# Splitting the last weight load by unit, with its own completion semaphore

A Trainium2 kernel in raw Bass, reviewed for correctness before it was run.

## The reference

~~~python
import numpy as np
import jax
import jax.numpy as jnp
def _softmax(x, axis=-1):
    return jax.nn.softmax(x, axis=axis)
def _gelu(x):
    return jax.nn.gelu(x, approximate=True)
def _silu(x):
    return jax.nn.silu(x)
def _sigmoid(x):
    return jax.nn.sigmoid(x)
def _layernorm(x, axis=-1, eps=1e-5):
    m = jnp.mean(x, axis=axis, keepdims=True)
    v = jnp.var(x, axis=axis, keepdims=True)
    return (x - m) / jnp.sqrt(v + eps)
def _scatter_add(tgt, idx, src, axis=0):
    return tgt.at[idx].add(src)
def _segment_sum(src, seg, n):
    return jax.ops.segment_sum(src, seg, n)
kernel_name = 'mk_conv_preact_d1_conv_nchw256_54c41c'
def setup_inputs(seed: int = 0):
    np.random.seed(seed)
    _w = jnp.asarray
    def _rec_inputs():
        import jax
        import jax.numpy as jnp
        _gk = jax.random.key(seed)
        x = -0.0003957 + 1 * jax.random.normal(jax.random.fold_in(_gk, 1), (64, 256, 28, 28), jnp.float32)
        return x
    x = _rec_inputs()
    def _L0_conv_setup():
        import jax, jax.numpy as jnp
        import numpy as np
        from jax import lax
        K = 8
        SCALE = 100.0
        @jax.custom_vjp
        def bin_w(x):
            return jnp.sign(x)
        def _bin_w_fwd(x):
            return (jnp.sign(x), None)
        def _bin_w_bwd(_, g):
            return (g,)
        bin_w.defvjp(_bin_w_fwd, _bin_w_bwd)
        @jax.custom_vjp
        def bin_a(x):
            return jnp.sign(x)
        def _bin_a_fwd(x):
            return (jnp.sign(x), x)
        def _bin_a_bwd(x, g):
            return (g * jnp.clip(2.0 - jnp.abs(2.0 * x), 0.0, None),)
        bin_a.defvjp(_bin_a_fwd, _bin_a_bwd)
        @jax.custom_vjp
        def sdp(m, z, rv):
            return (rv @ z)[0] + m
        def _sdp_fwd(m, z, rv):
            return ((rv @ z)[0] + m, rv)
        def _sdp_bwd(rv, g):
            grad_m = g
            grad_z = rv.T @ g[None, :] * np.sqrt(SCALE)
            return (grad_m, grad_z, jnp.zeros_like(rv))
        sdp.defvjp(_sdp_fwd, _sdp_bwd)
        def _forward(x, M, Z, alpha, rv):
            N = M.size
            m = M.reshape(N)
            z = Z.reshape(K, N)
            A = m * m + jnp.sum(z * z, axis=0) / SCALE
            inv = lax.rsqrt(A)
            m_used = m + lax.stop_gradient(m * inv - m)
            z_used = z + lax.stop_gradient(z * inv - z)
            w = sdp(m_used, z_used, rv)
            bw = bin_w(w).reshape(M.shape)
            ba = bin_a(x)
            out = lax.conv_general_dilated(ba, bw, window_strides=(1, 1), padding=((1, 1), (1, 1)), dimension_numbers=('NCHW', 'OIHW', 'NCHW'))
            return out * alpha
        key = jax.random.key(seed)
        k1, k2, k3, k4, k5 = jax.random.split(key, 5)
        x = jax.random.normal(k1, (64, 256, 28, 28), dtype=jnp.float32)
        M = jax.random.normal(k2, (256, 256, 3, 3), dtype=jnp.float32)
        Z = jax.random.normal(k3, (8, 256, 256, 3, 3), dtype=jnp.float32)
        alpha = jax.random.uniform(k4, (256, 1, 1), dtype=jnp.float32)
        rv = jax.random.normal(k5, (1, 8), dtype=jnp.float32) * np.float32(1.0 / np.sqrt(SCALE))
        return {'x': x, 'M': M, 'Z': Z, 'alpha': alpha, 'rv': rv}
    _L0_conv_all = _L0_conv_setup()
    _L0_conv_in = {k: v for k, v in _L0_conv_all.items() if k in ('M', 'Z', 'alpha', 'rv', )}
    del _L0_conv_all
    return {
        "x": x,
        "L0_conv_M": _L0_conv_in["M"],
        "L0_conv_Z": _L0_conv_in["Z"],
        "L0_conv_alpha": _L0_conv_in["alpha"],
        "L0_conv_rv": _L0_conv_in["rv"],
    }
def reference(x, L0_conv_M, L0_conv_Z, L0_conv_alpha, L0_conv_rv):
    import jax
    import jax.numpy as jnp
    def _L0_conv_ref(x, M, Z, alpha, rv):
        import jax, jax.numpy as jnp
        import numpy as np
        from jax import lax
        K = 8
        SCALE = 100.0
        @jax.custom_vjp
        def bin_w(x):
            return jnp.sign(x)
        def _bin_w_fwd(x):
            return (jnp.sign(x), None)
        def _bin_w_bwd(_, g):
            return (g,)
        bin_w.defvjp(_bin_w_fwd, _bin_w_bwd)
        @jax.custom_vjp
        def bin_a(x):
            return jnp.sign(x)
        def _bin_a_fwd(x):
            return (jnp.sign(x), x)
        def _bin_a_bwd(x, g):
            return (g * jnp.clip(2.0 - jnp.abs(2.0 * x), 0.0, None),)
        bin_a.defvjp(_bin_a_fwd, _bin_a_bwd)
        @jax.custom_vjp
        def sdp(m, z, rv):
            return (rv @ z)[0] + m
        def _sdp_fwd(m, z, rv):
            return ((rv @ z)[0] + m, rv)
        def _sdp_bwd(rv, g):
            grad_m = g
            grad_z = rv.T @ g[None, :] * np.sqrt(SCALE)
            return (grad_m, grad_z, jnp.zeros_like(rv))
        sdp.defvjp(_sdp_fwd, _sdp_bwd)
        def _forward(x, M, Z, alpha, rv):
            N = M.size
            m = M.reshape(N)
            z = Z.reshape(K, N)
            A = m * m + jnp.sum(z * z, axis=0) / SCALE
            inv = lax.rsqrt(A)
            m_used = m + lax.stop_gradient(m * inv - m)
            z_used = z + lax.stop_gradient(z * inv - z)
            w = sdp(m_used, z_used, rv)
            bw = bin_w(w).reshape(M.shape)
            ba = bin_a(x)
            out = lax.conv_general_dilated(ba, bw, window_strides=(1, 1), padding=((1, 1), (1, 1)), dimension_numbers=('NCHW', 'OIHW', 'NCHW'))
            return out * alpha
        return _forward(x, M, Z, alpha, rv)
    def _gn(v, G=32, eps=1e-5):
        B_, C_, H_, W_ = v.shape
        g = v.reshape(B_, G, C_ // G, H_, W_)
        m = jnp.mean(g, axis=(2, 3, 4), keepdims=True)
        s = jnp.var(g, axis=(2, 3, 4), keepdims=True)
        return ((g - m) / jnp.sqrt(s + eps)).reshape(v.shape)
    def _ln_c(v, eps=1e-6):
        m = jnp.mean(v, axis=1, keepdims=True)
        s = jnp.var(v, axis=1, keepdims=True)
        return (v - m) / jnp.sqrt(s + eps)
    def _ln_t(v, eps=1e-5):
        m = jnp.mean(v, axis=-1, keepdims=True)
        s = jnp.var(v, axis=-1, keepdims=True)
        return (v - m) / jnp.sqrt(s + eps)
    def _to_tokens(v):
        B_, C_, H_, W_ = v.shape
        return v.reshape(B_, C_, H_ * W_).transpose(0, 2, 1)
    def _from_tokens(t, like):
        B_, C_, H_, W_ = like.shape
        return t.transpose(0, 2, 1).reshape(B_, C_, H_, W_)
    x = x + _L0_conv_ref(_gn(x), L0_conv_M, L0_conv_Z, L0_conv_alpha, L0_conv_rv)
    return x
_drawn_inputs = setup_inputs
def setup_inputs(seed=0):
    import zlib
    import numpy as np
    out = dict(_drawn_inputs(seed))
    spreads = {}
    factors = {}
    for name, (base, spread) in spreads.items():
        noise = np.random.default_rng([zlib.crc32(name.encode()), seed]).standard_normal(out[name].shape)
        drawn = base * np.exp(spread * noise) if base else spread * noise
        out[name] = jnp.asarray(drawn.astype(out[name].dtype))
    for name, factor in factors.items():
        out[name] = (out[name] * factor).astype(out[name].dtype)
    return out
~~~

## The kernel before

This version passed the check below.

Parts that the change does not touch are left out, as marked.

~~~python
from contextlib import ExitStack
import concourse.bass as bass
from concourse import mybir
P = 128
ALU = mybir.AluOpType
ACT = mybir.ActivationFunctionType
BF16 = mybir.dt.bfloat16
F32 = mybir.dt.float32
F32R = mybir.dt.float32r
I32 = mybir.dt.int32
I16 = mybir.dt.int16
U16 = mybir.dt.uint16
GROUPS = 32
GN_EPS = 1e-5
Z_SCALE = 100.0
PACK = 4095
FRACTION = 65536.0
TRI = 3
BODY = 4
TOP_ROWS = 17
SPLIT = 14
STAT_LEAD = 2
OWN_SLOTS = 4
ZR = 3
MR = 2
QR = 4
ACT_DRAWS = 3
def conv_preact(nc, x, M, Z, alpha, rv, out):
    N, C, H, W = x.shape
    K, CO, CI, KH, KW = Z.shape
    HALVES = C // P
    assert H == W and HALVES == 2 and CO == C and CI == C and KH == 3 and KW == 3
    TRIPLES = N // TRI
    BODIES = TRIPLES // BODY
    assert N % TRI == 1 and TRIPLES % BODY == 1 and BODIES > 3 and BODY % 2 == 0
    assert SPLIT * P < PACK / 2 and 9 * C - SPLIT * P < PACK / 2 and 9 * C * (PACK + 1) < 2 ** 24
    PIX = H * W
    HALF_PIX = PIX // 2
    PITCH = W + 1
    SPAN = H * PITCH
    TILES = TRI + 2
    TOP_PIX = TOP_ROWS * PITCH - 1
    MIDDLE = TOP_ROWS * PITCH
    REST = SPAN - 1 - MIDDLE
    HALF_SPAN = SPAN // 2
    SIDE_PIX = (REST // 2 + 1, REST // 2 - 1)
    assert REST % 4 == 2 and HALF_SPAN % PITCH == 0 and TOP_PIX % 2 == 0 and TRI * SIDE_PIX[0] <= 512 and TOP_PIX <= 512
    SLOTS = TRI * BODY
    SIGNS = (H + 2) * PITCH + 2
    TAPS = KH * KW
    CB = 32
    CW = CB * TAPS
    UNITS = HALVES * CI // CB
    LOADS = UNITS // 2
    PARTS = P // CB
    GROUP_UNITS = UNITS // HALVES
    CPG = C // GROUPS
    BLOCK = 32
    assert BLOCK % CPG == 0 and TRI * 4 <= BLOCK
    BUILD_AT = GROUP_UNITS // 2
    TAP_ROUNDS = 3
    QUAD = 32
    ROW_ORDER = (1, 0, 2)
    KQ = P // QUAD
    assert K // KQ == 2 and TAPS == 9
    CONST_STEPS = 2 * 4 + 3 + 1 + 1 + KQ
    DONE_EARLY = UNITS - 2
    PRODUCTS = HALVES * TAPS
    Z_FLOATS = ZR * K * 2 * CW
    X_FLOATS = max(SLOTS * HALVES * PIX, OWN_SLOTS * HALVES * PIX + Z_FLOATS)
    x_v = x.rearrange("n (h p) a b -> n p h (a b)", p=P)
    out_v = out.rearrange("n (h p) a b -> n p h (a b)", p=P)
    z_v = Z.rearrange("(q k) (h j o) i a b -> q h o k j (i a b)", k=KQ, j=KQ, o=QUAD)
    m_v = M.rearrange("o i a b -> o (i a b)")
    alpha_v = alpha.rearrange("(h p) a b -> h p (a b)", p=P)
    with ExitStack() as ctx:
        def sb(name, shape, dt):
            return ctx.enter_context(nc.sbuf_tensor(name, shape, dt))
        def psum(name, shape, dt):
            return ctx.enter_context(nc.psum_tensor(name, shape, dt))
        def sem(name):
            return ctx.enter_context(nc.semaphore(name))
        x_flat = sb("x_sb", [P, X_FLOATS], F32)
        signs = sb("signs", [P, 2 * TRI, HALVES, SIGNS], F32R)
        wts = sb("wts", [P, HALVES, TAPS, P], F32R)
        m_sb = sb("m_sb", [P, ZR, 2 * CW], F32)
        m_sq = sb("m_sq", [P, MR, 2 * CW], F32)
        part = sb("part", [P, TILES, 512], I32)
        whole = sb("whole", [P, 2, TRI, SPAN], I32)
# ... lines 90 to 94 left out
        hundredth = sb("hundredth", [P, QUAD], F32)
        select = sb("select", [P, KQ, QUAD], F32)
        mix = sb("mix", [P, K // KQ, QUAD], F32)
        unread = sb("unread", [P, 2, PIX], BF16)
        bn = sb("bn", [P, TRI, 4, 6], F32)
# ... lines 100 to 104 left out
        mean_sq = sb("mean_sq", [P, BODY, TRI, 2], F32)
        var = sb("var", [P, BODY, TRI, 2], F32)
        var_eps = sb("var_eps", [P, BODY, TRI, 2], F32)
        rstd = sb("rstd", [P, BODY, TRI, 2], F32)
        shift = sb("shift", [P, BODY, TRI, 2], F32)
        x_sb = x_flat[:, 0:SLOTS * HALVES * PIX].rearrange("p (s h f) -> p s h f", h=HALVES, f=PIX)
        z_sb = x_flat[:, OWN_SLOTS * HALVES * PIX:OWN_SLOTS * HALVES * PIX + Z_FLOATS].rearrange(
            "p (r q j f) -> p r q j f", r=ZR, q=K // KQ, j=KQ)
        z_sq = whole[:].bitcast(F32).rearrange("p r t f -> p (r t f)")[:, 0:2 * K * CW].rearrange(
            "p (k f) -> p k f", k=K)
        low_flat = low[:].rearrange("p r t f -> p (r t f)")
        inv = low_flat[:, 0:QR * CW].rearrange("p (r f) -> p r f", r=QR)
        w = low_flat[:, QR * CW:2 * QR * CW].rearrange("p (r f) -> p r f", r=QR)
        w_sign = low_flat[:, 2 * QR * CW:2 * QR * CW + HALVES * PARTS * CW].bitcast(BF16).rearrange(
            "p (c h f) -> p c h f", c=HALVES, h=HALVES)
        conv_ps = [psum(f"conv_ps{i}", [P, 512], F32) for i in range(TILES)]
        wt_ps = [psum(f"wt_ps{i}", [P, 512], F32) for i in range(3)]
        q_ps = [conv_ps[2], conv_ps[3], conv_ps[4], wt_ps[0]]
        a_ps = wt_ps[1:3]
        taps_ps = [conv_ps[1], conv_ps[1], conv_ps[1], conv_ps[2], conv_ps[3], wt_ps[1]]
        rv_loaded = sem("rv_loaded")
        alpha_loaded = sem("alpha_loaded")
        part_loaded = [[sem(f"part_loaded{p}_{i}") for i in range(ZR)] for p in range(K // KQ)]
        x_loaded = [sem(f"x_loaded{i}") for i in range(SLOTS)]
        stored = [sem(f"stored{i}") for i in range(SLOTS)]
        const_step = sem("const_step")
        borders_zero = sem("borders_zero")
        mix_step = sem("mix_step")
        z_squares_done = sem("z_squares_done")
        dve_squares_done = sem("dve_squares_done")
        m_squares_done = sem("m_squares_done")
        q_done = sem("q_done")
        a_first_done = sem("a_first_done")
        a_done = sem("a_done")
        a_full = sem("a_full")
        inv_done = sem("inv_done")
        w_done = sem("w_done")
        w_sign_done = sem("w_sign_done")
        taps_done = sem("taps_done")
        act_wts_done = sem("act_wts_done")
        dve_wts_done = sem("dve_wts_done")
        act_sums_done = sem("act_sums_done")
        dve_sums_done = sem("dve_sums_done")
        bn_step = sem("bn_step")
        grp_step = sem("grp_step")
        grp_done = sem("grp_done")
        var_step = sem("var_step")
        var_done = sem("var_done")
        rstd_done = sem("rstd_done")
        shift_done = sem("shift_done")
        signs_done = sem("signs_done")
        first_done = sem("first_done")
        rest_done = sem("rest_done")
        part_done = sem("part_done")
        whole_done = sem("whole_done")
        low_done = sem("low_done")
        out_done = sem("out_done")
        rows_done = sem("rows_done")
        def loaded(c, p):
            return part_loaded[p][c % ZR], 16 * (KQ + 1 - p) * (c // ZR + 1)
        def part_number(c, p, u=0):
            return 2 * c + p + 1 + (u if c == LOADS - 1 and p == 1 else 0)
        ALONE = (0, 1, 5)
        def alone(n):
            return len([i for i in ALONE if i < n]) if isinstance(n, int) else len(ALONE)
        def need(eng, s, value):
            if not (isinstance(value, int) and value <= 0):
                eng.wait_ge(s, value)
        def bodies(eng, body):
            body(0, BODY, True, False)
            with eng.Fori(1, BODIES - 1, 1) as r:
                body(r, BODY, False, False)
            body(BODIES - 1, BODY, False, True)
        def width(t, last):
            return 1 if last and t == BODY + 1 else 0 if last and t > BODY + 1 else TRI
        def slot_of(t, j):
            return (TRI * t + j) % SLOTS
        def laps(t, j):
            return (TRI * t + j) // SLOTS
        def columns(b):
            return TOP_PIX if b < TRI else TRI * SIDE_PIX[b - TRI] if b < TILES else HALF_SPAN
        END, ONE = BODY, BODY + 1
        FIRST = tuple(TILES + i for i in range(2 * TRI))
        LAST = tuple((END, b) for b in FIRST) + ((ONE, TILES), (ONE, TILES + 1))
        BEFORE = (TRIPLES - 1) * TRI * HALVES
        def first_tile(k):
            return 0 if isinstance(k, int) and k <= 0 else k * TILES + 1
        LAST_TILE = first_tile(TRIPLES - 1)
        def bank(b):
            return (b + 1) % TILES
        def tile_ahead(t, i, first):
            return FIRST[-1 - i] if first and t == 1 else TILES - 1 - i
        def flat_tile(v, b):
            return v if b < TRI or b >= TILES else v.rearrange("p (j f) -> p j f", j=TRI)
        def image_tile(v, b, skip=0, drop=0):
            if b < TRI:
                return v[:, b, skip:TOP_PIX - drop]
            if b >= TILES:
                j, half = divmod(b - TILES, 2)
                return v[:, j, half * HALF_SPAN + skip:(half + 1) * HALF_SPAN - drop]
            start = MIDDLE + (0, SIDE_PIX[0])[b - TRI]
            return v[:, :, start + skip:start + SIDE_PIX[b - TRI] - drop]
        def sums_of_tile(b, at, skip, drop):
            if b < TRI or b >= TILES:
                return conv_ps[at][:, skip:columns(b) - drop]
            v = conv_ps[at][:, 0:columns(b)].rearrange("p (j f) -> p j f", j=TRI)
            return v[:, :, skip:SIDE_PIX[b - TRI] - drop]
        block = ctx.enter_context(nc.Block())
        @block.sync
        def _(sp):
            def load_weights(c):
                b, h = divmod(c, HALVES)
                need(sp, q_done, 2 * (c - ZR + 1))
                need(sp, z_squares_done, 2 * (c - ZR + 1))
                need(sp, dve_squares_done, 2 * (c - ZR + 1))
                need(sp, m_squares_done, c - ZR + 1)
                cols = slice(b * 2 * CW, (b + 1) * 2 * CW)
                for kq in range(K // KQ):
                    for j in range(KQ):
                        sp.dma_start(z_sb[:, c % ZR, kq, j], z_v[kq, h, :, :, j, cols]
                                     ).then_inc(part_loaded[kq][c % ZR], 16)
                    if kq == 0:
                        sp.dma_start(m_sb[:, c % ZR], m_v[h * P:(h + 1) * P, cols]
                                     ).then_inc(part_loaded[kq][c % ZR], 16)
            def load(r, t, j, first):
                if not (first and laps(t, j) == 0):
                    sp.wait_ge(stored[slot_of(t, j)], (r + laps(t, j)) * 16)
                sp.dma_start(x_sb[:, slot_of(t, j)], x_v[r * SLOTS + TRI * t + j]).then_inc(x_loaded[slot_of(t, j)], 16)
            def store(r, t, j):
                sp.wait_ge(out_done, (r * SLOTS + TRI * t + j + 1) * HALVES)
                sp.dma_start(out_v[r * SLOTS + TRI * t + j], x_sb[:, slot_of(t, j)]).then_inc(stored[slot_of(t, j)], 16)
            for c in range(LOADS):
                load_weights(c)
                if c == 1:
                    load(0, 0, 0, True)
            for i in range(1, SLOTS):
                if i == OWN_SLOTS:
                    sp.wait_ge(q_done, UNITS)
                    sp.wait_ge(z_squares_done, part_number(LOADS - 1, 1, 1))
                    sp.wait_ge(dve_squares_done, part_number(LOADS - 1, 1, 1))
                load(0, i // TRI, i % TRI, True)
                if i == TRI:
                    for h in range(HALVES):
                        sp.dma_start(alpha_sb[:, h:h + 1], alpha_v[h]).then_inc(alpha_loaded, 16)
            def body(r, count, first, last):
                for t in range(count):
                    store(r, t, 0)
                    store(r, t, 1)
                    if width(t + BODY, last) > 0:
                        load(r, t + BODY, 0, first)
                    store(r, t, 2)
                    for j in range(1, width(t + BODY, last)):
                        load(r, t + BODY, j, first)
            bodies(sp, body)
            def store_rows(t, j, r0, r1):
                n = (BODIES - 1) * SLOTS + TRI * t + j
                sp.dma_start(out_v[n][:, :, r0 * W:r1 * W],
                             x_sb[:, slot_of(t, j), :, r0 * W:r1 * W]).then_inc(stored[slot_of(t, j)], 16)
            for j in range(TRI):
                sp.wait_ge(out_done, BEFORE + (j + 1) * HALVES)
                store_rows(END, j, 0, H)
            sp.wait_ge(rows_done, HALVES)
            store_rows(ONE, 0, 0, H // 2)
            sp.wait_ge(out_done, N * HALVES)
            store_rows(ONE, 0, H // 2, H)
            for n in range(SLOTS):
                sp.wait_ge(stored[n], 16 * (len(range(n, N, SLOTS)) + (1 if n == slot_of(ONE, 0) else 0)))
        @block.tensor
        def _(pe):
            def q_sums(c, p):
                pe.wait_ge(*loaded(c, p))
                for u in range(2):
                    unit, cols = 2 * c + u, slice(u * CW, (u + 1) * CW)
                    if p == 0:
                        need(pe, w_done, unit - 3)
                    for j in range(KQ):
                        mm = pe.matmul(q_ps[unit % 4][j * QUAD:(j + 1) * QUAD, 0:CW], mix[:, p],
                                       z_sb[:, c % ZR, p, j, cols], start=p == 0, stop=p == 1)
                    if p == 1:
                        mm.then_inc(q_done, 1)
                if p == 0:
                    for u in range(2):
                        for j in range(KQ):
                            pe.matmul(q_ps[(2 * c + u) % 4][j * QUAD:(j + 1) * QUAD, 0:CW],
                                      one[:, j * QUAD:(j + 1) * QUAD], m_sb[:, c % ZR, u * CW:(u + 1) * CW],
                                      start=False, stop=False)
            def a_sums(c, p):
                for u in range(2):
                    unit = 2 * c + u
                    pe.wait_ge(z_squares_done, part_number(c, p, u))
                    pe.wait_ge(dve_squares_done, part_number(c, p, u))
                    if p == 0:
                        need(pe, a_full, unit - 1)
                    for j in range(KQ):
                        mm = pe.matmul(a_ps[u][j * QUAD:(j + 1) * QUAD, 0:CW], hundredth[:],
                                       z_sq[:, p * KQ + j, u * CW:(u + 1) * CW], start=p == 0, stop=p == 1)
                    if p == 1:
                        mm.then_inc(a_done, 1)
                    elif u == 1:
                        mm.then_inc(a_first_done, 1)
            def pack(n, h):
                ch, g = divmod(n, TAP_ROUNDS)
                v = w_sign[:, ch, h].rearrange("p (i t) -> p t i", t=TAPS)
                for t in range(KW):
                    tap = ROW_ORDER[g] * KW + t
                    o = taps_ps[n][:, t * P:(t + 1) * P]
                    if h == 0:
                        pe.matmul(o, v[:, tap, :], ident[:, 0], start=t == 0, stop=False, skip_group_check=True)
                    else:
                        pe.matmul(o, v[:, tap, :], ident[:, 1], start=False, stop=False, skip_group_check=True)
                        mm = pe.matmul(o, v[:, tap, :], ident[:, 2], start=False, stop=True, skip_group_check=True)
# ... lines 316 to 325 left out
            def products(t, b, at, n0, n1):
                for n in range(n0, n1):
                    ch, place = divmod(n, TAPS)
                    row, kw = divmod(place, KW)
                    kh = ROW_ORDER[row]
                    skip = W if kh == 0 and (b < TRI or b >= TILES and (b - TILES) % 2 == 0) else 0
                    drop = W if kh == KH - 1 and (b == TRI + 1 or b >= TILES and (b - TILES) % 2 == 1) else 0
                    shift_by = kh * PITCH + kw
                    e = image_tile(signs[:, t % 2 * TRI:(t % 2 + 1) * TRI, ch, shift_by:shift_by + SPAN], b, skip,
                                   drop)
                    mm = pe.matmul(sums_of_tile(b, at, skip, drop), wts[:, ch, kh * KW + kw], e, start=n == 0,
                                   stop=n == PRODUCTS - 1, skip_group_check=True)
                return mm
            def first_products(t, b, at, images, number, begun=0):
                need(pe, low_done, number - TILES + 1)
                if begun < TAPS:
                    pe.wait_ge(signs_done, images * HALVES - 1)
                    products(t, b, at, begun, TAPS)
                pe.wait_ge(signs_done, images * HALVES)
                products(t, b, at, TAPS, SPLIT).then_inc(first_done, 1)
            def rest_products(t, b, at, number):
                pe.wait_ge(part_done, number + 1)
                products(t, b, at, SPLIT, PRODUCTS).then_inc(rest_done, 1)
            pe.wait_ge(const_step, CONST_STEPS)
            pe.wait_ge(mix_step, K)
            for c in range(LOADS):
                for p in range(K // KQ):
                    q_sums(c, p)
                    a_sums(c, p)
                if BUILD_AT <= c < BUILD_AT + TAP_ROUNDS:
                    pack_early(c - BUILD_AT)
            pe.wait_ge(act_wts_done, 1)
            pe.wait_ge(dve_wts_done, 2)
            pe.wait_ge(signs_done, 1)
            products(0, FIRST[0], 0, 0, TAPS)
            pe.wait_ge(w_done, DONE_EARLY)
            pe.wait_ge(w_sign_done, DONE_EARLY)
            pack(TAP_ROUNDS, 0)
            pack(TAP_ROUNDS + 1, 0)
            pe.wait_ge(a_full, UNITS - 1)
            pack(TAP_ROUNDS + 2, 0)
            pe.wait_ge(w_sign_done, UNITS)
            for n in range(TAP_ROUNDS, HALVES * TAP_ROUNDS):
                pack(n, 1)
            products(0, FIRST[1], 1, 0, TAPS)
            def first_triple():
                pe.wait_ge(act_wts_done, 3)
                first_products(0, FIRST[0], 0, 1, 0, TAPS)
                first_products(0, FIRST[1], 1, 1, 1, TAPS)
                pe.wait_ge(act_wts_done, 4)
                rest_products(0, FIRST[0], 0, 0)
                rest_products(0, FIRST[1], 1, 1)
# ... lines 378 to 381 left out
            def body(r, count, first, last):
                for t in range(count):
                    k = r * BODY + t
                    if first and t == 0:
                        first_triple()
                        continue
                    for b in range(TILES):
                        number = first_tile(k) + b
                        first_products(t, b, bank(b), k * TRI + min(b + 1, TRI), number)
                        if b == 0:
                            rest_products(t - 1, tile_ahead(t, 0, first), bank(TILES - 1), number - 1)
                        else:
                            rest_products(t, b - 1, bank(b - 1), number - 1)
            bodies(pe, body)
            for i, (t, b) in enumerate(LAST):
                images = N if t == ONE else N - TRI + (b - TILES) // 2
                first_products(t, b, bank(i), images, LAST_TILE + i)
                t, b = LAST[i - 1] if i > 0 else (END - 1, TILES - 1)
                rest_products(t, b, bank(i - 1), LAST_TILE + i - 1)
            rest_products(ONE, TILES + 1, bank(len(LAST) - 1), LAST_TILE + len(LAST) - 1)
        @block.scalar
        def _(act):
            act.dma_start(rv_sb[:], rv.to_broadcast([P, K])).then_inc(rv_loaded, 16)
            def part_squares(c, p, c0=0, c1=2 * CW):
                act.wait_ge(*loaded(c, p))
                if p == 0:
                    need(act, a_first_done, c)
                else:
                    need(act, a_done, 2 * c)
                nc.scalar.activation(z_sq[:, p * KQ:p * KQ + ACT_DRAWS, c0:c1], z_sb[:, c % ZR, p, 0:ACT_DRAWS, c0:c1],
                                     ACT.Square).then_inc(z_squares_done, 1)
            def unit_inv(c):
                act.wait_ge(a_full, c + 1)
                need(act, w_done, c - QR + 1)
                nc.scalar.activation(inv[:, c % QR], m_sq[:, c // 2 % MR, c % 2 * CW:(c % 2 + 1) * CW],
                                     ACT.Abs_reciprocal_sqrt).then_inc(inv_done, 1)
            def unit_sign(c):
                act.wait_ge(w_done, c + 1)
                b, h = divmod(c // 2, HALVES)
                ch, slot = divmod(b * 2 + c % 2, PARTS)
                nc.scalar.activation(w_sign[:, ch, h, slot * CW:(slot + 1) * CW], w[:, c % QR],
                                     ACT.Sign).then_inc(w_sign_done, 1)
            def copy_taps(n):
                ch, g = divmod(n, TAP_ROUNDS)
                act.wait_ge(taps_done, n + 1)
                nt = TAPS // TAP_ROUNDS
                g = ROW_ORDER[g]
                nc.scalar.activation(wts[:, ch, g * nt:(g + 1) * nt].rearrange("p t o -> p (t o)"),
                                     taps_ps[n][:, 0:nt * P], ACT.Copy).then_inc(act_wts_done, 1)
            def sums(r, t, j, block=None):
                block = t % BODY if block is None else block
                act.wait_ge(x_loaded[slot_of(t, j)], (r + laps(t, j) + 1) * 16)
                n = r * SLOTS + TRI * t + j
                need(act, act_sums_done, (n - alone(n)) * 2)
                x0 = x_sb[:, slot_of(t, j), 0]
                nc.scalar.activation(unread[:, 0], x0, ACT.Copy, scale=1.0 / PIX,
# ... lines 438 to 440 left out
            def deviation(g, t, j0, j1):
                act.wait_ge(var_done, g + 1)
                nc.scalar.activation(rstd[:, t % BODY, j0:j1], var_eps[:, t % BODY, j0:j1],
                                     ACT.Abs_reciprocal_sqrt).then_inc(rstd_done, 1)
            def half_signs(k, g, t, j, h):
                act.wait_ge(shift_done, g + 1)
                need(act, rest_done, first_tile(k - 1))
                o = signs[:, t % 2 * TRI + j, h, PITCH:(H + 1) * PITCH].rearrange(
                    "p (a b) -> p a b", b=PITCH)[:, :, 1:W + 1]
# ... lines 450 to 455 left out
            def fraction(b, at, number):
                act.wait_ge(first_done, number + 1)
                need(act, whole_done, number - TILES + 1)
                nc.scalar.activation(part[:, at, 0:columns(b)], conv_ps[at][:, 0:columns(b)], ACT.Copy,
                                     scale=-FRACTION / PACK, bias=FRACTION / 2).then_inc(part_done, 1)
            for c in range(LOADS - 1):
                part_squares(c, 0)
                if c >= 1:
# ... lines 464 to 468 left out
                if c >= 1:
                    unit_sign(2 * c - 2)
                    unit_sign(2 * c - 1)
                if c == LOADS - 4:
                    deviation(0, 0, 0, 1)
                    act.wait_ge(borders_zero, 3)
                if c == LOADS - 3:
                    half_signs(0, 0, 0, 0, 0)
                if c == LOADS - 2:
                    half_signs(0, 0, 0, 0, 1)
            part_squares(LOADS - 1, 0)
            unit_inv(UNITS - 4)
            unit_inv(UNITS - 3)
            part_squares(LOADS - 1, 1, 0, CW)
            part_squares(LOADS - 1, 1, CW, 2 * CW)
            unit_sign(UNITS - 4)
            unit_inv(UNITS - 2)
# ... lines 486 to 539 left out
            def body(r, count, first, last):
                for t in range(count):
                    k = r * BODY + t
                    if first and t == 0:
                        first_triple()
                        continue
                    if first and t == 1:
                        second_triple()
                        continue
                    if first and t == 2:
                        third_triple()
                        continue
                    later, then = width(t + STAT_LEAD, last), width(t + 1, last)
                    for b in range(TILES):
# ... lines 554 to 558 left out
                        if 2 <= b < 2 + then:
                            image_signs(k + 1, k + 3, t + 1, b - 2)
            bodies(act, body)
            for i, (t, b) in enumerate(LAST):
                fraction(b, bank(i), LAST_TILE + i)
# ... lines 564 to 568 left out
        def _(pool):
# ... lines 570 to 574 left out
            after(nc.gpsimd.memset(select[:], 0.0))
            for k in range(KQ):
                after(nc.gpsimd.affine_select(out=select[:, k], in_=select[:, k], compare_op=ALU.not_equal, fill=1.0,
                                              base=-k, pattern=[[-KQ, QUAD]], channel_multiplier=1))
            after(nc.gpsimd.memset(one[:], 0.0))
            after(nc.gpsimd.affine_select(out=one[:], in_=one[:], compare_op=ALU.not_equal, fill=1.0, base=0,
                                          pattern=[[-1, P]], channel_multiplier=1))
            after(nc.gpsimd.memset(hundredth[:], 1.0 / Z_SCALE))
            after(nc.gpsimd.affine_select(out=hundredth[:], in_=hundredth[:], compare_op=ALU.is_ge, fill=0.0, base=0,
                                          pattern=[[-KQ, QUAD]], channel_multiplier=1))
            after(nc.gpsimd.affine_select(out=hundredth[:], in_=hundredth[:], compare_op=ALU.is_ge, fill=0.0,
                                          base=KQ - 1, pattern=[[KQ, QUAD]], channel_multiplier=-1))
            for k, value in enumerate((1.0, PACK + 1.0, -1.0)):
                after(nc.gpsimd.memset(ident[:, k], 0.0))
# ... lines 589 to 596 left out
            def variance(g, t, j0, j1, spot=None):
                pool.wait_ge(grp_done, g + 1)
                v = slice(j0, j1)
                spot = t % BODY if spot is None else spot
                mean = grp[:, spot, v, 0:4:2]
                nc.gpsimd.tensor_tensor(mean_sq[:, t % BODY, v], mean, mean, ALU.mult).then_inc(var_step, 1)
                pool.wait_ge(var_step, g * 2 + 1)
                nc.gpsimd.tensor_tensor(var[:, t % BODY, v], grp[:, spot, v, 1:4:2], mean_sq[:, t % BODY, v],
                                        ALU.subtract).then_inc(var_step, 1)
            for i in range(TRI):
                variance(i, 0, i, i + 1, BODY + i)
            def body(r, count, first, last):
                for t in range(count):
                    if width(t + 1, last) > 0:
                        variance(r * BODY + t + 3, t + 1, 0, width(t + 1, last))
            bodies(pool, body)
            variance(TRIPLES + 2, ONE, 0, 1)
        @block.vector
        def _(dve):
            dve.wait_ge(rv_loaded, 16)
            dve.wait_ge(const_step, 1 + KQ)
            for kq in range(K // KQ):
                nc.vector.tensor_scalar(mix[:, kq], select[:, 0], rv_sb[:, kq * KQ:kq * KQ + 1], None,
                                        ALU.mult).then_inc(mix_step, 1)
            for k in range(1, KQ):
                for kq in range(K // KQ):
                    dve.wait_ge(mix_step, (k - 1) * (K // KQ) + kq + 1)
                    nc.vector.scalar_tensor_tensor(out=mix[:, kq], in0=select[:, k],
                                                   scalar=rv_sb[:, kq * KQ + k:kq * KQ + k + 1], in1=mix[:, kq],
                                                   op0=ALU.mult, op1=ALU.add).then_inc(mix_step, 1)
            def part_squares(c, p, c0=0, c1=2 * CW):
                dve.wait_ge(*loaded(c, p))
                if p == 0:
                    need(dve, a_first_done, c)
                else:
                    need(dve, a_done, 2 * c)
                z = z_sb[:, c % ZR, p, ACT_DRAWS:KQ, c0:c1]
                nc.vector.tensor_tensor(z_sq[:, p * KQ + ACT_DRAWS:(p + 1) * KQ, c0:c1], z, z,
                                        ALU.mult).then_inc(dve_squares_done, 1)
            def m_squares(c):
                need(dve, inv_done, 2 * (c - MR + 1))
                nc.vector.tensor_tensor(m_sq[:, c % MR], m_sb[:, c % ZR], m_sb[:, c % ZR],
                                        ALU.mult).then_inc(m_squares_done, 1)
            def unit_a_sum(c):
                dve.wait_ge(a_done, c + 1)
                dve.wait_ge(m_squares_done, c // 2 + 1)
                m = m_sq[:, c // 2 % MR, c % 2 * CW:(c % 2 + 1) * CW]
                nc.vector.tensor_tensor(m, a_ps[c % 2][:, 0:CW], m, ALU.add).then_inc(a_full, 1)
            def unit_w(c):
                dve.wait_ge(inv_done, c + 1)
                dve.wait_ge(q_done, c + 1)
                need(dve, w_sign_done, c - QR + 1)
                nc.vector.tensor_tensor(w[:, c % QR], q_ps[c % 4][:, 0:CW], inv[:, c % QR],
                                        ALU.mult).then_inc(w_done, 1)
            def copy_taps(n):
# ... lines 652 to 657 left out
            def steps(n):
                return alone(n) * 6 + (n - alone(n)) * 3
            def stats_of_both(i, q0, q1):
                dve.wait_ge(x_loaded[i], 16)
# ... lines 662 to 684 left out
            def half_sums(r, t, j, block=None):
                c = chan[:, t % BODY if block is None else block, j]
                n = steps(r * SLOTS + TRI * t + j)
                nc.vector.bn_aggr(c[:, 2:4], bn[:, j, 0:2].rearrange("p c k -> p (c k)")).then_inc(bn_step, 1)
# ... lines 689 to 699 left out
            def group_turn(g, t, images, block=None):
                need(dve, act_sums_done, (images - alone(images)) * 2)
                dve.wait_ge(dve_sums_done, images)
                nc.vector.transpose(by_value[:, t % 2], chan[:, t % BODY if block is None else block].rearrange("p j k -> p (j k)")
                                    ).then_inc(grp_step, 1)
            def group_add(g, t):
# ... lines 706 to 712 left out
            def group_back(g, t, spot=None):
                spot = t % BODY if spot is None else spot
                dve.wait_ge(grp_step, g * 3 + 3)
                nc.vector.transpose(grp[:, spot].rearrange("p (g c) k -> p g (c k)", c=CPG // 4),
                                    group_mean[:, t % 2].unsqueeze(2).to_broadcast([P, BLOCK // CPG, CPG])
                                    ).then_inc(grp_done, 1)
            def negative_mean(g, t, j0, j1, spot=None):
                spot = t % BODY if spot is None else spot
                dve.wait_ge(rstd_done, g + 1)
                nc.vector.scalar_tensor_tensor(out=shift[:, t % BODY, j0:j1], in0=grp[:, spot, j0:j1, 0:4:2],
                                               scalar=-1.0, in1=rstd[:, t % BODY, j0:j1], op0=ALU.mult,
                                               op1=ALU.mult).then_inc(shift_done, 1)
            def high(v):
                return v.bitcast(I16)[..., 1::2]
            def high_sum(k, t, b, at, number):
                dve.wait_ge(rest_done, number + 1)
# ... lines 729 to 752 left out
            def group_steps(g, t, images, spot, block=None):
# ... lines 754 to 756 left out
                group_back(g, t, spot)
            for c in range(LOADS - 1):
                part_squares(c, 0)
                m_squares(c)
# ... lines 761 to 768 left out
                if c == 3:
                    sums_of_both(0)
                    group_steps(0, 0, 1, BODY)
                if c == LOADS - 4:
                    bounded(0, 0, 0, 1)
                unit_a_sum(2 * c)
                unit_a_sum(2 * c + 1)
                if c == LOADS - 4:
                    negative_mean(0, 0, 0, 1, BODY)
            part_squares(LOADS - 1, 0)
            m_squares(LOADS - 1)
            unit_w(UNITS - 4)
            unit_w(UNITS - 3)
            part_squares(LOADS - 1, 1, 0, CW)
            part_squares(LOADS - 1, 1, CW, 2 * CW)
            copy_taps(2)
            unit_a_sum(UNITS - 2)
# ... lines 786 to 842 left out
            def body(r, count, first, last):
                for t in range(count):
                    k = r * BODY + t
                    if first and t == 0:
                        first_triple()
                        continue
# ... lines 849 to 853 left out
                    for b in range(TILES):
                        if b == 0:
                            group_turn(k + 3, t + 1, k * TRI + TRI + then)
                        if b == 1:
                            group_back(k + 3, t + 1)
                        if b >= 2 and b - 2 < later and b > 2:
                            sums(r, t + STAT_LEAD, b - 2, lambda: tile_sums(k, t, b - 2, bank(b - 2), start + b - 2))
                        elif b >= 2:
                            tile_sums(k, t, b - 2, bank(b - 2), start + b - 2)
                        elif b == 0 and later > 0:
                            sums(r, t + STAT_LEAD, 0, lambda: tile_sums(k - 1, t - 1, TILES - 2, bank(TILES - 2),
                                                                        start - 2))
                        else:
                            tile_sums(k - 1, t - 1, TILES - 2 + b, bank(TILES - 2 + b), start + b - 2)
                        if 1 <= b < 1 + TRI:
# ... lines 869 to 886 left out
            for i, (t, b) in enumerate(LAST):
# ... lines 888 to 895 left out
                if half == 0:
                    outputs(t, j, end, rows_done if t == ONE else None, 0, H // 2)
                else:
                    outputs(t, j, end, out_done, H // 2, H)
_INS = ['x', 'L0_conv_M', 'L0_conv_Z', 'L0_conv_alpha', 'L0_conv_rv']
def kernel(**inputs):
# ... lines 902 to 907 left out
    for name in _INS:
        a = _np.ascontiguousarray(inputs[name])
        arrays[f"in_{name}_dram"] = a
        args.append(nc.dram_tensor(f"in_{name}_dram", a.shape, _mybir.dt.from_np(a.dtype), kind="ExternalInput").ap())
    args.append(nc.dram_tensor("out_0_dram", inputs["x"].shape, _mybir.dt.float32, kind="ExternalOutput").ap())
    conv_preact(nc, *args)
    r = _run(nc, [arrays], core_ids=[0])
    return r.results[0]["out_0_dram"]
~~~

## The change

The last part of the Z weights is fetched as two sets of four DMAs, one per unit of `CW` columns, instead of four DMAs that cover both units. The second set reports on a new semaphore, `last_unit_loaded`, and `loaded(c, p, u)` gives each consumer the semaphore and count for the unit it needs. The tensor, scalar and vector engines can then start the first unit's sums and squares while the second unit is still on its way, which shortens the tail of the weight build before the convolution starts.

~~~diff
--- before.py
+++ after.py
@@ -124,8 +124,9 @@
         taps_ps = [conv_ps[1], conv_ps[1], conv_ps[1], conv_ps[2], conv_ps[3], wt_ps[1]]
         rv_loaded = sem("rv_loaded")
         alpha_loaded = sem("alpha_loaded")
         part_loaded = [[sem(f"part_loaded{p}_{i}") for i in range(ZR)] for p in range(K // KQ)]
+        last_unit_loaded = sem("last_unit_loaded")
         x_loaded = [sem(f"x_loaded{i}") for i in range(SLOTS)]
         stored = [sem(f"stored{i}") for i in range(SLOTS)]
         const_step = sem("const_step")
         borders_zero = sem("borders_zero")
@@ -159,9 +160,11 @@
         whole_done = sem("whole_done")
         low_done = sem("low_done")
         out_done = sem("out_done")
         rows_done = sem("rows_done")
-        def loaded(c, p):
+        def loaded(c, p, u=0):
+            if c == LOADS - 1 and p == 1 and u == 1:
+                return last_unit_loaded, 16 * KQ
             return part_loaded[p][c % ZR], 16 * (KQ + 1 - p) * (c // ZR + 1)
         def part_number(c, p, u=0):
             return 2 * c + p + 1 + (u if c == LOADS - 1 and p == 1 else 0)
         ALONE = (0, 1, 5)
@@ -219,8 +222,15 @@
                 need(sp, dve_squares_done, 2 * (c - ZR + 1))
                 need(sp, m_squares_done, c - ZR + 1)
                 cols = slice(b * 2 * CW, (b + 1) * 2 * CW)
                 for kq in range(K // KQ):
+                    if c == LOADS - 1 and kq == 1:
+                        for u in range(2):
+                            for j in range(KQ):
+                                sp.dma_start(z_sb[:, c % ZR, kq, j, u * CW:(u + 1) * CW],
+                                             z_v[kq, h, :, :, j, (2 * b + u) * CW:(2 * b + u + 1) * CW]
+                                             ).then_inc(last_unit_loaded if u == 1 else part_loaded[kq][c % ZR], 16)
+                        break
                     for j in range(KQ):
                         sp.dma_start(z_sb[:, c % ZR, kq, j], z_v[kq, h, :, :, j, cols]
                                      ).then_inc(part_loaded[kq][c % ZR], 16)
                     if kq == 0:
@@ -271,11 +281,11 @@
                 sp.wait_ge(stored[n], 16 * (len(range(n, N, SLOTS)) + (1 if n == slot_of(ONE, 0) else 0)))
         @block.tensor
         def _(pe):
             def q_sums(c, p):
-                pe.wait_ge(*loaded(c, p))
                 for u in range(2):
                     unit, cols = 2 * c + u, slice(u * CW, (u + 1) * CW)
+                    pe.wait_ge(*loaded(c, p, u))
                     if p == 0:
                         need(pe, w_done, unit - 3)
                     for j in range(KQ):
                         mm = pe.matmul(q_ps[unit % 4][j * QUAD:(j + 1) * QUAD, 0:CW], mix[:, p],
@@ -348,11 +358,12 @@
                 products(t, b, at, SPLIT, PRODUCTS).then_inc(rest_done, 1)
             pe.wait_ge(const_step, CONST_STEPS)
             pe.wait_ge(mix_step, K)
             for c in range(LOADS):
-                for p in range(K // KQ):
-                    q_sums(c, p)
-                    a_sums(c, p)
+                q_sums(c, 0)
+                a_sums(c, 0)
+                q_sums(c, 1)
+                a_sums(c, 1)
                 if BUILD_AT <= c < BUILD_AT + TAP_ROUNDS:
                     pack_early(c - BUILD_AT)
             pe.wait_ge(act_wts_done, 1)
             pe.wait_ge(dve_wts_done, 2)
@@ -402,9 +413,9 @@
         @block.scalar
         def _(act):
             act.dma_start(rv_sb[:], rv.to_broadcast([P, K])).then_inc(rv_loaded, 16)
             def part_squares(c, p, c0=0, c1=2 * CW):
-                act.wait_ge(*loaded(c, p))
+                act.wait_ge(*loaded(c, p, c0 // CW))
                 if p == 0:
                     need(act, a_first_done, c)
                 else:
                     need(act, a_done, 2 * c)
@@ -624,9 +635,9 @@
                     nc.vector.scalar_tensor_tensor(out=mix[:, kq], in0=select[:, k],
                                                    scalar=rv_sb[:, kq * KQ + k:kq * KQ + k + 1], in1=mix[:, kq],
                                                    op0=ALU.mult, op1=ALU.add).then_inc(mix_step, 1)
             def part_squares(c, p, c0=0, c1=2 * CW):
-                dve.wait_ge(*loaded(c, p))
+                dve.wait_ge(*loaded(c, p, c0 // CW))
                 if p == 0:
                     need(dve, a_first_done, c)
                 else:
                     need(dve, a_done, 2 * c)
~~~

## The check

The check is the build for the chip, then a run in the instruction-level simulator with its race detector on. The run must end, and the outputs must be finite and agree with the reference within bounds. The ways it can end:

A. it passes
B. a data race: two accesses to the same memory (SBUF, PSUM or DRAM) that nothing orders, a PSUM bank conflict among them
C. a semaphore race: a wait that different increments can meet, or an increment or clear that is not ordered with a wait and can change what the wait sees
D. deadlock or hang: instructions wait on each other for ever, whether the build finds the cycle, the simulator stops, or the run times out
E. NaN or inf turns up in an output or on the way
F. wrong values: finite, but they differ from the reference by more than the check allows
G. a read of memory that was never written or still holds another tile's data, or an access out of bounds
H. the build refuses the kernel: no space, an operand or instruction that the hardware rules do not allow, or a check of the builder such as low-precision accumulation
I. the chip stops the program with an error

## The review, before the run

Constants: `KQ` = 4, `K // KQ` = 2, `CW` = 288, `UNITS` = 16, `LOADS` = 8, `ZR` = 3. The special case is c = 7, p = 1, slot 7 % 3 = 1.

**Semaphore counts.** `part_loaded[1][1]` receives loads 1, 4 and 7. Loads 1 and 4 add four DMAs of 16 each. Load 7 now adds only its four u = 0 DMAs, again 64, so the total is 192. `loaded(7, 1, 0)` asks for 16 * 4 * 3 = 192, which only full arrival meets. `last_unit_loaded` receives four DMAs and is waited on at `16 * KQ` = 64. For p = 0, the five DMAs (four Z, one M) and their count are untouched. The `break` leaves the `kq` loop at its last trip, and the M load belongs to `kq == 0`, so nothing is skipped.

**Early increments on a reused semaphore.** Load 7 shares its semaphore with load 4. Before issuing, SP waits for `q_done` >= 10, `z_squares_done` >= 10 and `dve_squares_done` >= 10. PE now waits once per unit, but its u = 1 wait for load 4 still precedes the matmul that raises `q_done` to 10. All load-4 waits have therefore passed before load 7 can increment.

**Addresses.** The source is `(2 * b + u) * CW` onward with b = 3, ending at 8 * 288 = 2304 = 256 * 9, in bounds. The destination `u * CW:(u + 1) * CW` matches the columns the old wide DMA gave each unit. The [128, 288] against [32, 4, 288] shapes keep the relation of the old [128, 576] against [32, 4, 576]. Runs are 1152 bytes.

**Reads while the second half is in flight.** This is the place that deserves the least trust. ACT's u = 0 square reads draws 0 to 2 with a row step of 576, and u = 1 DMAs write the gaps between those rows. The bytes are disjoint: 0:288 against 288:576 in each draw. The old code already interleaved this way. ACT wrote the second half of `z_sq` while PE read the first, and `store_rows` read half the rows of an image while DVE could write the rest. That version passed, so a strided footprint alone raises no report.

**Each consumer of the second half.**
- PE moved the wait inside the unit loop: `pe.wait_ge(*loaded(c, p, u))`, before any matmul on those columns.
- ACT and DVE use `c0 // CW`. Load 7 is called with `0, CW` and `CW, 2 * CW`, which gives u = 0 and 1. Full-width calls occur for c < 7 or p = 0, where `loaded` ignores u.
- `m_squares` follows `part_squares(c, 0)`, whose wait covers M.

**Slot reuse.** Z overlays x slots from `OWN_SLOTS` on. SP holds those loads for `q_done` >= 16 and both square counts at `part_number(7, 1, 1)` = 17. Increments are 14 for c < 7, one for (7, 0), then two, so 17 includes the u = 1 reads. `q_done` = 15 no longer implies the whole load landed. Its consumer `unit_w(14)` touches only PSUM, `inv` and `w`.

**PSUM.** Unit 14 uses `conv_ps[4]` and unit 15 uses `wt_ps[0]`; start/stop flags and the guards `w_done`, `a_full` are unchanged. The unrolled PE loop emits the same order as before.

**Deadlock.** SP issues all eight DMAs without a wait between them, and no consumer must progress for the second set to be issued. PE finishes u = 0, then waits only on a DMA. ACT and DVE need `a_done` >= 14 from load 6, as before.

**Build and numerics.** There is one more semaphore and no new SBUF. The arithmetic and accumulation order are identical.

Chances: A 94%, B 2%, C 1%, D 1%, E 0.3%, F 0.7%, G 0.4%, H 0.5%, I 0.1%.

Forecast: A

## The result

The version passed the check. It also gave the right result on a Trainium2 chip.

## An earlier try

An earlier version of this change failed with a semaphore race:

~~~text
SemaphoreRace: Activation (I-2804) waits for semaphore $106 part_loaded1_1 >= 192, which can be met by SP (I-141) (incremented it to 144), SP (I-142) (incremented it to 160), SP (I-143) (incremented it to 176), SP (I-144) (incremented it to 192) and also by SP (I-145) (incremented it to 208), SP (I-146) (incremented it to 224), SP (I-147) (incremented it to 240), SP (I-148) (incremented it to 256): on hardware the wait may pass after either.
~~~

From that version to this one:

~~~diff
--- before.py
+++ after.py
@@ -119,18 +119,19 @@
             "p (c h f) -> p c h f", c=HALVES, h=HALVES)
         conv_ps = [psum(f"conv_ps{i}", [P, 512], F32) for i in range(TILES)]
         wt_ps = [psum(f"wt_ps{i}", [P, 512], F32) for i in range(3)]
         q_ps = [conv_ps[2], conv_ps[3], conv_ps[4], wt_ps[0]]
         a_ps = wt_ps[1:3]
         taps_ps = [conv_ps[1], conv_ps[1], conv_ps[1], conv_ps[2], conv_ps[3], wt_ps[1]]
         rv_loaded = sem("rv_loaded")
         alpha_loaded = sem("alpha_loaded")
         part_loaded = [[sem(f"part_loaded{p}_{i}") for i in range(ZR)] for p in range(K // KQ)]
+        last_unit_loaded = sem("last_unit_loaded")
         x_loaded = [sem(f"x_loaded{i}") for i in range(SLOTS)]
         stored = [sem(f"stored{i}") for i in range(SLOTS)]
         const_step = sem("const_step")
         borders_zero = sem("borders_zero")
         mix_step = sem("mix_step")
         z_squares_done = sem("z_squares_done")
         dve_squares_done = sem("dve_squares_done")
         m_squares_done = sem("m_squares_done")
         q_done = sem("q_done")
@@ -155,20 +156,21 @@
         signs_done = sem("signs_done")
         first_done = sem("first_done")
         rest_done = sem("rest_done")
         part_done = sem("part_done")
         whole_done = sem("whole_done")
         low_done = sem("low_done")
         out_done = sem("out_done")
         rows_done = sem("rows_done")
         def loaded(c, p, u=0):
-            late = 16 * KQ * u if c == LOADS - 1 and p == 1 else 0
-            return part_loaded[p][c % ZR], 16 * (KQ + 1 - p) * (c // ZR + 1) + late
+            if c == LOADS - 1 and p == 1 and u == 1:
+                return last_unit_loaded, 16 * KQ
+            return part_loaded[p][c % ZR], 16 * (KQ + 1 - p) * (c // ZR + 1)
         def part_number(c, p, u=0):
             return 2 * c + p + 1 + (u if c == LOADS - 1 and p == 1 else 0)
         ALONE = (0, 1, 5)
         def alone(n):
             return len([i for i in ALONE if i < n]) if isinstance(n, int) else len(ALONE)
         def need(eng, s, value):
             if not (isinstance(value, int) and value <= 0):
                 eng.wait_ge(s, value)
         def bodies(eng, body):
@@ -220,19 +222,19 @@
                 need(sp, dve_squares_done, 2 * (c - ZR + 1))
                 need(sp, m_squares_done, c - ZR + 1)
                 cols = slice(b * 2 * CW, (b + 1) * 2 * CW)
                 for kq in range(K // KQ):
                     if c == LOADS - 1 and kq == 1:
                         for u in range(2):
                             for j in range(KQ):
                                 sp.dma_start(z_sb[:, c % ZR, kq, j, u * CW:(u + 1) * CW],
                                              z_v[kq, h, :, :, j, (2 * b + u) * CW:(2 * b + u + 1) * CW]
-                                             ).then_inc(part_loaded[kq][c % ZR], 16)
+                                             ).then_inc(last_unit_loaded if u == 1 else part_loaded[kq][c % ZR], 16)
                         break
                     for j in range(KQ):
                         sp.dma_start(z_sb[:, c % ZR, kq, j], z_v[kq, h, :, :, j, cols]
                                      ).then_inc(part_loaded[kq][c % ZR], 16)
                     if kq == 0:
                         sp.dma_start(m_sb[:, c % ZR], m_v[h * P:(h + 1) * P, cols]
                                      ).then_inc(part_loaded[kq][c % ZR], 16)
             def load(r, t, j, first):
                 if not (first and laps(t, j) == 0):
~~~

## Which parts matter

Each of these was run through the same check:

- the change without its part at lines 223 to 223 (from `for j in range(KQ):`) of the kernel before: deadlocked ("DeadlockException: Deadlock detected! / simulate(): machine quiescent with 33 timeline(s) still parked — deadlock: /   core 0 I-152: parked on SemWait { wait: SyncWait { sync_type: semaphore, id: 139, ant_name: Some("q_done"), wait_mode: sem_ge_imm, wait_value: Some(16), wait_reg: None }, receive_overhead_ns: 0 }")
- the change without its part at lines 275 to 278 (from `pe.wait_ge(*loaded(c, p))`) of the kernel before: failed with a data race ("RaceCondition: Single-core race (core 0) / READ(x_sb) without proper synchronization with prior op WRITE(x_sb) that updates last_unit_loaded to 16, but this READ only waited on last_unit_loaded >= 0. The prior op is SDMA packets on HWDGE queue of SP (qSPDynamicHW) engines 0,1,2,3,4,5,6,7,8,9,10,11,12,13,14,15 (#73 on engine 0). / Prior Instruction I-145 :  SP DMACopy out=[dt.float32@x_sb_set+13472:[[20096, 128], [1, 1], [1, 288]]] in=[dt.float32@in_L0_conv_Z_dram_set+2656224:[[2304, 32], [589824, 4], [1, 288]]] queue=qSPDynamicHW mode=Copy oob_is_err=Tru")
- the change without its part at lines 406 to 628 (from `act.wait_ge(*loaded(c, p))`) of the kernel before: failed with a data race ("RaceCondition: Single-core race (core 0) / READ(x_sb) without proper synchronization with prior op WRITE(x_sb) that updates last_unit_loaded to 16, but this READ only waited on last_unit_loaded >= 0. The prior op is SDMA packets on HWDGE queue of SP (qSPDynamicHW) engines 0,1,2,3,4,5,6,7,8,9,10,11,12,13,14,15 (#73 on engine 0). / Prior Instruction I-145 :  SP DMACopy out=[dt.float32@x_sb_set+13472:[[20096, 128], [1, 1], [1, 288]]] in=[dt.float32@in_L0_conv_Z_dram_set+2656224:[[2304, 32], [589824, 4], [1, 288]]] queue=qSPDynamicHW mode=Copy oob_is_err=Tru")

## Why

The change holds because each wait on the last Z part (c = 7, p = 1) has a count that only the DMAs for the waited bytes can complete. With `KQ` = 4, `LOADS` = 8 and `ZR` = 3, the split concerns c = 7, p = 1, in slot 7 % 3 = 1.

**The second semaphore.** `part_loaded[1][1]` receives 64 from each of loads 1 and 4, then 64 from the u = 0 DMAs of load 7, which makes 192. The wait for u = 0 asks for `16 * (KQ + 1 - p) * (c // ZR + 1)` = 192, so every increment must have landed. The u = 1 DMAs raise only `last_unit_loaded`, and `return last_unit_loaded, 16 * KQ` asks for all 64.

The earlier try kept one semaphore and added `late` to the u = 1 threshold. Eight DMAs could then raise the semaphore to 256 while a wait sat at 192. The tool reported that SP I-145 to I-148 could meet that wait as well as I-141 to I-144. The Trainium skill's page on DMA bandwidth and descriptors gives the cause: engines finish independently, so a later transfer's increments can fill an earlier one's count.

**Reuse of `part_loaded[1][1]`.** Before load 7, SP waits for `q_done`, `z_squares_done` and `dve_squares_done` at 2 * (7 - 3 + 1) = 10. Each of these follows its engine's wait for load 4, so load 7 cannot meet an old wait. Dropping such a guard was not run.

**The producer side.** Without the part at line 223, SP issues full-width DMAs on `part_loaded` alone. In code order, PE reaches `q_sums(7, 1)` with u = 1 and waits on `last_unit_loaded`, ahead of the matmul that would bring `q_done` to 16. SP has passed its load loop and stands at `sp.wait_ge(q_done, UNITS)`, the only SP wait on `q_done` for 16. SP waits for PE, and PE waits for increments that no instruction carries. The tool prints a wait on `q_done` for 16 at I-152 and names no engine; that it is SP's, and where PE stands, are read from the code.

**The consumer side.** PE's `pe.wait_ge(*loaded(c, p, u))` now sits inside the unit loop. Without that part, the default u = 0 leaves the second half unwaited, and the run ended in a data race. Putting the ACT and DVE waits back to `loaded(c, p)`, which leaves the second half unwaited there too, gave the same message.

Both races name I-145 as the writer. Its output offset 13472 is 6272 (`OWN_SLOTS * HALVES * PIX`) + 4608 (slot 1) + 2304 (kq = 1) + 288 (u = 1), which is the first late DMA of load 7. Its source offset 2656224 is 4 * 589824 + 128 * 2304 + 7 * 288, the matching kq, h and column block.

**Reads beside DMAs in flight.** ACT's first-half square reads columns 0:288 of three draws while DMAs fill 288:576. Nothing orders the two, but the bytes are disjoint, and the passing run reported nothing.

**Overlay by x.** SP holds x slots from `OWN_SLOTS` on until `q_done` is 16 and both square counts reach 14 + 1 + 2 = 17. Those counts include the u = 1 readers.

**Not settled.** The ACT and DVE parts were left out together, and the race text does not name the reading engine, so each alone is not run. The unrolled PE loop keeps the order by reading; its removal is not run. No run shown measures a gain in time.

## On a chip

This version gave the right result on a Trainium2 chip, but one right result does not cover every order in which the DMA engines can finish. The skill's DMA page says that the engines post their increments independently and that only the full count means all data has landed. By the code, both waits ask for the full count of everything that can have been issued on their semaphore by then.

## The review in hindsight

The forecast was right. The deciding step was the count under "Semaphore counts": 64 + 64 + 64 = 192 on `part_loaded[1][1]`, "which only full arrival meets", with a separate 64 on `last_unit_loaded`. That is exactly what the earlier try lacked.

The list of consumers decided the rest. The review checked PE's moved wait and the `c0 // CW` argument for ACT and DVE call by call. The runs with those parts left out show that the PE wait and the ACT and DVE pair are needed.

The early-increment check, with SP's guards at 10, closed the remaining way for the shared semaphore to mislead an older wait.

One emphasis was off. The review gave the least trust to the strided reads beside DMAs in flight, and it rested their safety partly on similar patterns in the version before. The bytes are disjoint, as it also said, and no run shown failed there. The runs that failed did so at the semaphore choice, the producer's increments and the consumers' waits.

## What to carry to other kernels

When a load is split so that a consumer can start on the first piece, give the later piece its own semaphore. While both pieces can be in flight, a higher threshold on the same semaphore lets the later DMAs' increments meet the earlier wait, as the earlier try showed. Then check that the producer raises the new semaphore by the full awaited count, and that every engine that reads the later piece waits on it, or on an increment that follows another engine's wait on it. The runs with parts left out show a deadlock for the first omission and data races for the second.
